# A change to a kernel

A Trainium2 kernel in Tile for eight cores. Each change is traced through the code before it is run; then its result is given, and at the end why.

## The inputs

From the reference program:

~~~python
kernel_name = 'mk_macaron_d1_jaxref_r8_72aaf0'
_drawn_inputs = setup_float32
def setup_float32(seed: int=0):
    np.random.seed(seed)
    _w = jnp.asarray
    def _L0_attn_setup():
        import jax, jax.numpy as jnp
        import numpy as np
        N_HEADS = 16
        ROPE_BASE = 10000.0
        def _rope(x):
            B, L, H, Dh = x.shape
            half = Dh // 2
            inv_freq = 1.0 / ROPE_BASE ** (jnp.arange(0, half, dtype=jnp.float32) / half)
            ang = jnp.arange(L, dtype=jnp.float32)[:, None] * inv_freq[None, :]
            cos = jnp.concatenate([jnp.cos(ang), jnp.cos(ang)], axis=-1).astype(x.dtype)
            sin = jnp.concatenate([jnp.sin(ang), jnp.sin(ang)], axis=-1).astype(x.dtype)
            cos = cos[None, :, None, :]
            sin = sin[None, :, None, :]
            x1, x2 = (x[..., :half], x[..., half:])
            rot = jnp.concatenate([-x2, x1], axis=-1)
            return x * cos + rot * sin
        key = jax.random.key(0)
        k1, k2, k3 = jax.random.split(key, 3)
        B, L, D = (2, 256, 128)
        x = jax.random.normal(k1, (B, L, D), dtype=jnp.float32)
        w_qkv = jax.random.normal(k2, (3 * D, D), dtype=jnp.float32) * D ** (-0.5)
        w_out = jax.random.normal(k3, (D, D), dtype=jnp.float32) * D ** (-0.5)
        return {'x': x, 'w_qkv': w_qkv, 'w_out': w_out}
    _L0_attn_in = _L0_attn_setup()
    def _L0_ffn_setup():
        import jax, jax.numpy as jnp
        import numpy as np
        B, S, D, E, F = (2, 256, 128, 14, 256)
        key = jax.random.key(0)
        k = jax.random.split(key, 4)
        h = jax.random.normal(k[0], (B, S, D), dtype=jnp.float32)
        router_w = jax.random.normal(k[1], (D, E), dtype=jnp.float32) * 0.02
        w1 = jax.random.uniform(k[2], (E, D, F), dtype=jnp.float32, minval=-1.0, maxval=1.0) * float(np.sqrt(6.0 / D))
        w2 = jax.random.uniform(k[3], (E, F, D), dtype=jnp.float32, minval=-1.0, maxval=1.0) * float(np.sqrt(6.0 / F))
        b1 = jnp.zeros((E, F), dtype=jnp.float32)
        b2 = jnp.zeros((E, D), dtype=jnp.float32)
        return {'h': h, 'router_w': router_w, 'w1': w1, 'b1': b1, 'w2': w2, 'b2': b2}
    _L0_ffn_in = _L0_ffn_setup()
    _d = {'L0_attn_x': _L0_attn_in['x'], 'L0_attn_w_qkv': _L0_attn_in['w_qkv'], 'L0_attn_w_out': _L0_attn_in['w_out'], 'L0_ffn_router_w': _L0_ffn_in['router_w'], 'L0_ffn_w1': _L0_ffn_in['w1'], 'L0_ffn_b1': _L0_ffn_in['b1'], 'L0_ffn_w2': _L0_ffn_in['w2'], 'L0_ffn_b2': _L0_ffn_in['b2']}
    _x0 = _d['L0_attn_x']
    _d['L0_attn_x'] = jax.random.normal(jax.random.fold_in(jax.random.key(0), 1), (4, 1024, 128), dtype=_x0.dtype)
    del _x0
    return _d
def setup_float32(seed=0):
    import zlib
    import numpy as np
    out = dict(_drawn_inputs(seed))
    spreads = {'L0_ffn_b1': (0.0, 0.711), 'L0_ffn_b2': (0.0, 0.684)}
    factors = {}
    for name, (base, spread) in spreads.items():
        noise = np.random.default_rng([zlib.crc32(name.encode()), seed]).standard_normal(out[name].shape)
        drawn = base * np.exp(spread * noise) if base else spread * noise
        out[name] = jnp.asarray(drawn.astype(out[name].dtype))
    for name, factor in factors.items():
        out[name] = (out[name] * factor).astype(out[name].dtype)
    return out
def setup_inputs():
    return {k: jnp.asarray(v).astype(jnp.bfloat16) for k, v in setup_float32(0).items()}
~~~

## The kernel

This version passes the check below.

~~~python
from contextlib import nullcontext
from functools import partial
import numpy as np
import ml_dtypes
import concourse.tile as tile
from concourse import mybir
import concourse.bass as bass
from concourse.libnrt import (
    PhysicalAddress,
    get_dma_mask_from_physical,
    logical_to_physical_core_id,
)
BF = mybir.dt.bfloat16
F32 = mybir.dt.float32
U32 = mybir.dt.uint32
AF = mybir.ActivationFunctionType
OP = mybir.AluOpType
ENG = mybir.EngineType
NE = 14
SCALE = 8.0 ** -0.5
SAFE = 64.0
def input_shard_spec():
    return {"L0_attn_x": (("core_a", "core_b"), "hbm", None)}
def _tables():
    p = np.arange(128)
    d = p % 8
    inv = 1.0 / 10000.0 ** (np.arange(4, dtype=np.float32) / 4.0)
    ang = np.arange(1024, dtype=np.float32)[:, None] * inv[None, :].astype(np.float32)
    perm = (4 * np.arange(128)[None, :] + np.arange(4)[:, None]).reshape(-1)
    perm = np.concatenate([perm, 512 + perm])
    c, s = np.cos(ang)[perm], np.sin(ang)[perm]
    cos = c[:, d % 4].T
    sin = s[:, d % 4].T
    tab = np.zeros((2, 128, 1024), np.float32)
    for h in range(2):
        tab[h, :, :512] = cos[:, h * 512 : h * 512 + 512]
        tab[h, :, 512:] = sin[:, h * 512 : h * 512 + 512]
    cf = np.zeros((128, 176), np.float32)
    cf[:, :14] = np.arange(14)[None, :]
    cf[:, 160:] = p[:, None] // 8 == np.arange(16)[None, :]
    cf[:, 18:22] = -0.5
    cf[:, 22] = np.e
    cf[:, 32:160] = np.eye(128)
    cb = np.eye(128).astype(np.float32)
    sel = np.zeros((NE, NE, 128), np.float32)
    for e in range(NE):
        sel[e, e, :] = 1.0
    bf = ml_dtypes.bfloat16
    blk = p[:, None] // 8 == p[None, :] // 8
    blob = np.concatenate([cf.view(bf), cb.astype(bf), blk.astype(bf)], axis=1)
    return tab.astype(bf), blob, sel.astype(bf)
def kernel(tc, ins, outs):
    nc = tc.nc
    x_in, out = ins["L0_attn_x"], outs[0]
    tab_np, cb_np, sel_np = _tables()
    tab_d = nc.inline_tensor(tab_np, name="rope_tab")
    cb_d = nc.inline_tensor(cb_np, name="const_bf16")
    sel_d = nc.inline_tensor(sel_np, name="const_sel")
    pid = nc.sync.partition_id()
    with (
        tc.sbuf_pool(name="const", bufs=1) as cp,
        tc.sbuf_pool(name="work", bufs=2) as wp,
        tc.sbuf_pool(name="probs", bufs=8) as prp,
        tc.psum_pool(name="ps", bufs=1) as pp,
    ):
        x0 = cp.tile([128, 4, 128], BF, name="x0")
        nc.sync.dma_start(out=x0[:], in_=x_in[0].rearrange("(p t) d -> p t d", t=4))
        cblob = cp.tile([128, 608], BF, name="cblob")
        nc.scalar.dma_start(out=cblob[:], in_=cb_d[:, :])
        w1 = cp.tile([128, NE, 256], BF, name="w1")
        nc.sync.dma_start(out=w1[:], in_=ins["L0_ffn_w1"][:, :, :].rearrange("e d f -> d e f"))
        rw = cp.tile([128, NE], BF, name="rw")
        nc.scalar.dma_start(out=rw[:], in_=ins["L0_ffn_router_w"][:, :])
        sel = cp.tile([NE, NE, 128], BF, name="sel")
        nc.scalar.dma_start(out=sel[:], in_=sel_d[:, :, :])
        biasw = cp.tile([128, 384], BF, name="bias")
        bias = biasw[:NE]
        wq = cp.tile([128, 4, 128], BF, name="wq")
        nc.scalar.dma_start(
            out=wq[:, :3], in_=ins["L0_attn_w_qkv"][:, :].rearrange("(c p) d -> p c d", p=128)
        )
        nc.scalar.dma_start(out=wq[:, 3], in_=ins["L0_attn_w_out"][:, :])
        w2 = cp.tile([128, NE, 2, 128], BF, name="w2")
        nc.sync.dma_start(
            out=w2[:], in_=ins["L0_ffn_w2"][:, :, :].rearrange("e (p c) d -> p e c d", c=2)
        )
        tab = cp.tile([128, 1024], BF, name="tab")
        nc.sync.dma_start(
            out=tab[:], in_=tab_d[bass.ds(pid % 2, 1), :, :].rearrange("o p f -> p (o f)")
        )
        cf = cblob[:, :352].bitcast(F32)
        ident = cblob[:, 352:480]
        blk = cblob[:, 480:]
        identf = cf[:, 32:160]
        iota = cf[:, :NE]
        neghalf = cf[:, 18:22]
        w1v = w1[:].rearrange("d e (f c) -> d e c f", c=2)
        b1v = bias[:, :256].rearrange("e (f c) -> e c f", c=2)
        b2v = bias[:, 256:]
        b1w = biasw[:, :256].rearrange("e (f c) -> e c f", c=2)
        warm = cp.tile([128, 512], BF, name="warm")
        nc.vector.memset(warm[:], 0.0)
        def keep_warm(k, tag="acc", bufs=1):
            pz = pp.tile([128, 512], F32, tag=tag, name="pz", bufs=bufs)
            for _ in range(k):
                nc.tensor.matmul(pz[:], warm[:, :128], warm[:], start=True, stop=True)
        vaug = cp.tile([128, 8, 4, 4, 32], BF, name="vaug")
        vflat = vaug[:].rearrange("p k i (w jj) c -> p k (i w) jj c", jj=2)
        nc.gpsimd.memset(vaug[:, :4], 0.0)
        nc.vector.memset(vaug[:, 4:], 0.0)
        nc.vector.memset(biasw[:], 0.0)
        onew = cp.tile([128, 1, 128], BF, name="onew")
        nc.vector.memset(onew[:], 0.0)
        nc.gpsimd.dma_start(out=bias[:, :256], in_=ins["L0_ffn_b1"][:, :])
        nc.gpsimd.dma_start(out=bias[:, 256:], in_=ins["L0_ffn_b2"][:, :])
        wT = cp.tile([128, 6, 128], BF, name="wT")
        def prep_weights():
            pw = pp.tile([128, 4, 128], BF, tag="o", name="pw")
            for c in range(4):
                nc.tensor.transpose(pw[:, c], wq[:, c], ident)
            nc.scalar.copy(wT[:, :4], pw[:])
            for c in range(2):
                src = wT[:, c].rearrange("p (h t u) -> p h t u", t=2, u=4)
                dst = wT[:, 4 + c].rearrange("p (h t u) -> p h t u", t=2, u=4)
                nc.gpsimd.tensor_scalar(dst[:, :, 0], src[:, :, 1], -1.0, 1.0, op0=OP.mult, op1=OP.mult)
                nc.gpsimd.tensor_copy(dst[:, :, 1], src[:, :, 0])
        relaxed = [False]
        lastpow = [None]
        ended = []
        busy = set()
        def layernorm(xs, T):
            st = wp.tile([128, T, 6], F32, tag=f"st{T}", name="st")
            mv = wp.tile([128, T, 2], F32, tag=f"mv{T}", name="mv")
            for t in range(T):
                nc.vector.bn_stats(st[:, t], xs[:, t])
            for t in range(T):
                nc.vector.bn_aggr(mv[:, t], st[:, t])
            ve = wp.tile([128, T], F32, tag=f"ve{T}", name="ve")
            nc.vector.tensor_scalar(ve[:], mv[:, :, 1], 1e-5, None, op0=OP.add)
            rs = wp.tile([128, T], F32, tag=f"rs{T}", name="rs")
            lastpow[0] = nc.gpsimd.tensor_tensor(rs[:], ve[:], neghalf[:, :T], op=OP.pow)
            yield
            if relaxed[0]:
                yield
            h = wp.tile([128, T, 128], BF, tag=f"h{T}", name="h")
            for t in range(T):
                nc.vector.tensor_scalar(
                    h[:, t], xs[:, t], mv[:, t, 0:1], rs[:, t : t + 1], op0=OP.subtract, op1=OP.mult
                )
            return h
        def transposed(h, T, key):
            ps = pp.tile([128, T, 128], BF, tag="m", name="psT")
            for t in range(T):
                nc.tensor.transpose(ps[:, t], h[:, t], ident)
            hT = wp.tile([128, T * 128], BF, tag=f"hT{key}", name="hT", bufs=4)
            nc.vector.tensor_copy(hT[:], ps[:].rearrange("p t n -> p (t n)"))
            return hT
        def front(xs, T, use_act, wide=False):
            n = T * 128
            h = yield from layernorm(xs, T)
            yield
            hT = transposed(h, T, f"f{T}")
            yield
            lg = pp.tile([128, T, 16], F32, tag="m", name="lg")
            for t in range(T):
                nc.tensor.matmul(lg[:, t, :NE], hT[:, t * 128 : t * 128 + 128], rw[:], start=True, stop=True)
            ls = wp.tile([128, T, NE], F32, tag=f"ls{T}", name="ls")
            mx = wp.tile([128, T, 8], F32, tag=f"mx{T}", name="mx")
            ix = wp.tile([128, T, 8], U32, tag=f"ix{T}", name="ix")
            oh = onew if wide else wp.tile([128, T, NE], BF, tag=f"oh{T}", name="oh")
            for t in range(T):
                nc.vector.max(mx[:, t], lg[:, t, :NE])
            for t in range(T):
                nc.vector.max_index(ix[:, t], mx[:, t], lg[:, t, :NE])
            ixf = wp.tile([128, T], F32, tag=f"ixf{T}", name="ixf")
            nc.vector.tensor_copy(ixf[:], ix[:, :, 0])
            for t in range(T):
                nc.vector.tensor_scalar(oh[:, t, :NE], iota, ixf[:, t : t + 1], None, op0=OP.is_equal)
            nc.vector.tensor_copy(ls[:], lg[:, :, :NE])
            yield
            if relaxed[0]:
                yield
            rows = 128 if wide else NE
            po = pp.tile([rows, n], BF, tag="m", name="po")
            for t in range(T):
                nc.tensor.transpose(po[:, t * 128 : t * 128 + 128], oh[:, t], ident)
            ohT = wp.tile([rows, n], BF, tag=f"ohT{T}{wide}", name="ohT", bufs=1 if wide else 4)
            nc.vector.tensor_copy(ohT[:], po[:])
            yield
            sh = wp.tile([128, T, NE], F32, tag=f"sh{T}", name="sh")
            nc.gpsimd.tensor_tensor(
                sh[:], ls[:], mx[:, :, 0:1].to_broadcast([128, T, NE]), op=OP.subtract
            )
            ex = wp.tile([128, T, NE], F32, tag=f"ex{T}", name="ex", bufs=4)
            if use_act:
                nc.scalar.activation(ex[:], sh[:], AF.Exp)
            else:
                nc.gpsimd.tensor_tensor(
                    ex[:], cf[:, 22:23].unsqueeze(1).to_broadcast([128, T, NE]), sh[:], op=OP.pow
                )
            return hT[:], ohT[:], ex
        def gate(ex, T):
            sm = wp.tile([128, T], F32, tag=f"sm{T}", name="sm", bufs=4)
            nc.vector.reduce_sum(sm[:], ex[:], axis=mybir.AxisListType.X)
            gw = wp.tile([128, T], F32, tag=f"gw{T}", name="gw", bufs=4)
            nc.vector.reciprocal(gw[:], sm[:])
            nc.vector.tensor_scalar(gw[:], gw[:], 0.5, None, op0=OP.mult)
            return gw
        def masks_by_dma(M, ohT, T):
            n = T * 128
            dr = tc.dram_tile([NE, n], BF)
            nc.sync.dma_start(out=dr[:, :], in_=ohT)
            nc.sync.dma_start(out=M, in_=dr.unsqueeze(0).to_broadcast([128, NE, n]))
        def hidden(T, tag):
            busy.add(tag)
            return pp.tile([128, 2, T * 128], F32, tag=tag, name="hid")
        def masks(T):
            return wp.tile([128, NE, T * 128], BF, tag=f"M{T}", name="M")
        def moe_up(T, hT, ohT, M, hid, per, lead=2, pool=0, late=False):
            n = T * 128
            xm = wp.tile([128, NE, n], BF, tag=f"xm{T}", name="xm")
            chunks = [range(e0, min(e0 + per, NE)) for e0 in range(0, NE, per)]
            def prepare(es):
                ee = slice(es[0], es[-1] + 1)
                eng = nc.gpsimd if es[0] < pool * per else nc.vector
                eng.tensor_tensor(
                    xm[:, ee], M[:, ee], hT.unsqueeze(1).to_broadcast([128, len(es), n]), op=OP.mult
                )
            def up(es):
                for e in es:
                    for c in range(2):
                        nc.tensor.matmul(
                            hid[:, c], w1v[:, e, c], xm[:, e], start=(e == 0 and c == 0), stop=False,
                            skip_group_check=True,
                        )
            for k in range(min(lead, len(chunks))):
                prepare(chunks[k])
            while late and not ended:
                yield
            for k in range(len(chunks)):
                yield 1
                if k + lead < len(chunks):
                    prepare(chunks[k + lead])
                up(chunks[k])
                if T == 1 and not late:
                    yield
            yield
            for c in range(2):
                nc.tensor.matmul(hid[:, c], b1v[:, c], ohT, start=False, stop=(c == 1), skip_group_check=True)
        def up_by_pe(T, cuts, hT, ohT, M, hid):
            n = T * 128
            xm = wp.tile([128, NE, n], BF, tag=f"xm{T}", name="xm")
            last = len(cuts) - 2
            def mask(k):
                e0, e1 = cuts[k], cuts[k + 1]
                pm = pp.tile([128, 4, n], F32, tag="S", name="pm", bufs=2)
                for e in range(e0, e1):
                    nc.tensor.matmul(pm[:, e - e0], sel[:, e], ohT, start=True, stop=True)
                nc.scalar.copy(M[:, e0:e1], pm[:, : e1 - e0])
            def mul(k):
                ee = slice(cuts[k], cuts[k + 1])
                nc.vector.tensor_tensor(
                    xm[:, ee], M[:, ee], hT.unsqueeze(1).to_broadcast([128, cuts[k + 1] - cuts[k], n]), op=OP.mult
                )
            def up(k):
                for e in range(cuts[k], cuts[k + 1]):
                    for c in range(2):
                        nc.tensor.matmul(
                            hid[:, c], w1v[:, e, c], xm[:, e], start=(e == 0 and c == 0), stop=False,
                            skip_group_check=True,
                        )
            mask(0)
            mask(1)
            yield
            mul(0)
            yield
            for k in range(last + 1):
                if k + 2 <= last:
                    mask(k + 2)
                if k == 0:
                    yield
                up(k)
                if k < last:
                    mul(k + 1)
                    yield
            for c in range(2):
                nc.tensor.matmul(hid[:, c], b1v[:, c], ohT, start=False, stop=(c == 1), skip_group_check=True)
        def moe_gelu(hid, T):
            g = wp.tile([128, 2, T * 128], BF, tag=f"g{T}", name="g")
            nc.scalar.activation(g[:], hid[:], AF.Gelu)
            busy.discard("hid")
            return g
        def moe_down(xs, T, res, ohTs, exs, M, g, on_act, pool=(), tag="o", bufs=1, step=None, gws=None, after=None, queue=None):
            n = T * 128
            per = T // len(ohTs)
            def bias2():
                for u, ohT in enumerate(ohTs):
                    s = slice(u * per * 128, (u + 1) * per * 128)
                    a = (ohT, b2v) if T == 1 else (b2v, ohT)
                    nc.tensor.matmul(po2[:, s], *a, start=False, stop=True, skip_group_check=True)
            def gates():
                gs = gws or [gate(ex, per) for ex in exs]
                return [gs[t // per][:, t % per : t % per + 1] for t in range(T)]
            gm = wp.tile([128, NE, 2, n], BF, tag=f"gm{T}", name="gm")
            po2 = pp.tile([128, n], F32, tag=tag, name="po2", bufs=bufs)
            busy.add("o")
            step = step or (2 if T == 2 else 4)
            chunks = [range(e0, min(e0 + step, NE)) for e0 in range(0, NE, step)]
            def masked(es):
                ee, ne = slice(es[0], es[-1] + 1), len(es)
                eng = nc.gpsimd if es[0] // step in pool else nc.vector
                eng.tensor_tensor(
                    gm[:, ee],
                    M[:, ee].unsqueeze(2).to_broadcast([128, ne, 2, n]),
                    g[:].unsqueeze(1).to_broadcast([128, ne, 2, n]),
                    op=OP.mult,
                )
            if queue is None:
                if 0 not in pool:
                    masked(chunks[0])
            else:
                queue += [partial(masked, es) for k, es in enumerate(chunks) if k not in pool]
            with tc.issue_after(after[0].ins) if after else nullcontext():
                for k in pool:
                    masked(chunks[k])
            for k, es in enumerate(chunks):
                yield 1
                if queue is not None:
                    while queue and queue[0].args[0][0] <= es[0]:
                        queue.pop(0)()
                elif k + 1 < len(chunks) and k + 1 not in pool:
                    masked(chunks[k + 1])
                for e in es:
                    for c in range(2):
                        first = e == 0 and c == 0
                        if T == 1:
                            nc.tensor.matmul(po2[:], gm[:, e, c], w2[:, e, c], start=first, stop=False, skip_group_check=True)
                        else:
                            nc.tensor.matmul(po2[:], w2[:, e, c], gm[:, e, c], start=first, stop=False, skip_group_check=True)
            gw = gates()
            bias2()
            if T == 1:
                nc.vector.scalar_tensor_tensor(
                    res[:, 0], po2[:], gw[0], xs[:, 0], op0=OP.mult, op1=OP.add
                )
                busy.discard("o")
                return
            yield
            oT = wp.tile([128, n], BF, tag=f"oT{T}", name="oT")
            if on_act:
                nc.scalar.copy(oT[:], po2[:])
            else:
                nc.vector.tensor_copy(oT[:], po2[:])
            busy.discard("o")
            yield
            pb = pp.tile([128, T, 128], BF, tag="m", name="pb")
            for t in range(T):
                nc.tensor.transpose(pb[:, t], oT[:, t * 128 : t * 128 + 128], ident)
            for t in range(T):
                nc.vector.scalar_tensor_tensor(
                    res[:, t], pb[:, t], gw[t], xs[:, t], op0=OP.mult, op1=OP.add
                )
        def run(g):
            while True:
                try:
                    next(g)
                except StopIteration as s:
                    return s.value
        x1 = cp.tile([128, 4, 128], F32, name="x1")
        qm = cp.tile([128, 16, 512], BF, name="qm")
        kvo = [cp.tile([128, 512], BF, name=f"kvo{g}") for g in range(2)]
        kvr = [cp.tile([128, 512], BF, name=f"kvr{g}") for g in range(2)]
        qs = {}
        def qkv(g):
            ts = slice(2 * g, 2 * g + 2)
            h2 = yield from layernorm(x1[:, ts], 2)
            yield
            hT = transposed(h2, 2, "a")
            yield
            tags = [dict(tag="S", bufs=2)] * 2 if g == 0 else [dict(tag="hid"), dict(tag="o")]
            pq = pp.tile([128, 2, 256], F32, name="pq", **tags[0])
            pr = pp.tile([128, 2, 256], F32, name="pr", **tags[1])
            for rot, t in ((4, pr), (0, pq)):
                for c in range(2):
                    nc.tensor.matmul(t[:, c], wT[:, (1 - c) + rot], hT[:], start=True, stop=True)
            pv = pp.tile([128, 2, 128], F32, tag="m", name="pv")
            for t in range(2):
                nc.tensor.matmul(pv[:, t], hT[:, t * 128 : t * 128 + 128], wT[:, 2], start=True, stop=True)
            rot = pr
            if g == 0:
                rot = wp.tile([128, 2, 256], BF, tag="rot", name="rot", bufs=1)
                nc.scalar.copy(rot[:], pr[:])
            nc.scalar.copy(kvo[g][:, 256:], pv[:].rearrange("p t d -> p (t d)"))
            yield
            s = slice(g * 256, g * 256 + 256)
            cos, sin = tab[:, s], tab[:, 512 + g * 256 : 768 + g * 256]
            a = wp.tile([128, 2, 256], BF, tag="ra", name="ra")
            b = wp.tile([128, 2, 256], BF, tag="rb", name="rb")
            nc.vector.tensor_tensor(a[:], pq[:], cos.unsqueeze(1).to_broadcast([128, 2, 256]), op=OP.mult)
            nc.vector.tensor_tensor(b[:], rot[:], sin.unsqueeze(1).to_broadcast([128, 2, 256]), op=OP.mult)
            nc.vector.tensor_tensor(kvo[g][:, :256], a[:, 0], b[:, 0], op=OP.add)
            q = wp.tile([128, 256], BF, tag="q", name="q")
            nc.vector.tensor_tensor(q[:], a[:, 1], b[:, 1], op=OP.add)
            qs[g] = q
            def separate(j):
                for h in range(j, 16, 4):
                    nc.vector.tensor_scalar(qm[:, h, s], q[:], cf[:, 160 + h : 161 + h], None, op0=OP.mult)
            separate(0)
            expand_v(kvo[g], 2 * g)
            exchange(g)
            expand_v(kvr[g], 2 * g + 1)
            for j in range(1, 4):
                yield
                separate(j)
        def expand_v(src, slot):
            v = src[:, 256:].rearrange("p (t iw jj d) -> p t iw jj d", t=2, iw=8, jj=2)
            for jj in range(2):
                nc.gpsimd.tensor_copy(
                    vflat[:, 2 * slot : 2 * slot + 2, :, jj, 16 * jj : 16 * jj + 8], v[:, :, :, jj]
                )
        def phys(logical):
            return PhysicalAddress.from_phys(logical_to_physical_core_id(logical))
        def hop(arm, rank):
            base = arm.logical - arm.logical % 8
            dst = phys(base + rank)
            return dst, get_dma_mask_from_physical(arm.pa.phys, dst.phys)
        def exchange(g):
            with tc.collective(
                replica_groups=[list(range(8))], shared_outs=[kvr[g][:]], sems=1, stream=f"x{g}"
            ) as cc:
                (rs,) = cc.sems
                for arm in tc.SwitchCoreId([ENG.Pool], n=128):
                    dst, mask = hop(arm, arm.logical % 8 ^ 1)
                    cc.remote_dma(
                        kvr[g][:], kvo[g][:], remote_sem=rs, pid=dst.pnc, routing_id=dst.rid,
                        dma_engine_mask=mask,
                    )
                    cc.wait_inc(rs, mask.bit_count(), acquire=[kvr[g][:]])
        def both(main, side):
            side = list(side)
            for _ in main:
                for g in list(side):
                    try:
                        next(g)
                    except StopIteration:
                        side.remove(g)
            return side
        def alternate(*gens):
            both(gens[0], gens[1:])
            for g in gens[1:]:
                run(g)
        class Result:
            def __init__(self, g):
                self.g, self.v = g, None
            def __iter__(self):
                self.v = yield from self.g
        def dummy(func):
            d = wp.tile([128, 1], F32, tag="dummy", name="dummy")
            nc.scalar.activation(d[:], cf[:, 22:23], func)
        order = tc.manual_schedule(engines={ENG.PE, ENG.Activation, ENG.DVE})
        order.__enter__()
        ts = [slice(0, 2), slice(2, 4)]
        dummy(AF.Gelu)
        keep_warm(9)
        fr = [Result(front(x0[:, ts[g]], 2, False)) for g in range(2)]
        f0, f1 = (iter(f) for f in fr)
        next(f0)
        next(f1)
        for jj in range(2):
            nc.vector.memset(vflat[:, :, :, jj, 16 * jj + 8 : 16 * jj + 9], 1.0)
        next(f0)
        next(f0)
        keep_warm(3)
        next(f1)
        next(f0)
        keep_warm(1)
        next(f1)
        keep_warm(2)
        next(f0)
        run(f0)
        hT0, ohT0, ex0 = fr[0].v
        M0, M1 = masks(2), masks(2)
        hid0 = hidden(2, "hid")
        keep_warm(2)
        next(f1)
        i0 = up_by_pe(2, [0, 2, 4, 8, 12, 14], hT0, ohT0, M0, hid0)
        next(i0)
        next(i0)
        keep_warm(3)
        next(f1)
        run(f1)
        masks_by_dma(M1[:], fr[1].v[1], 2)
        next(i0)
        keep_warm(1)
        run(i0)
        hT1, ohT1, ex1 = fr[1].v
        g0 = moe_gelu(hid0, 2)
        prep_weights()
        d0 = moe_down(x0[:, ts[0]], 2, x1[:, ts[0]], [ohT0], [ex0], M0, g0, True, pool=(6,))
        next(d0)
        hid1 = hidden(2, "acc")
        i1 = moe_up(2, hT1, ohT1, M1[:], hid1, 2, lead=3, pool=3)
        next(i1)
        for _ in range(8):
            next(d0)
        first = qkv(0)
        next(i1)
        run(d0)
        next(first)
        for _ in range(3):
            next(i1)
        next(first)
        run(i1)
        g1 = moe_gelu(hid1, 2)
        next(first)
        def second():
            yield from moe_down(x0[:, ts[1]], 2, x1[:, ts[1]], [ohT1], [ex1], M1, g1, False, pool=(5, 6))
            yield from qkv(1)
        sec = second()
        next(sec)
        next(first)
        dummy(AF.Exp)
        keep_warm(6)
        next(first)
        x2 = cp.tile([128, 4, 128], F32, name="x2")
        xo = cp.tile([128, 4, 128], BF, name="xo")
        kts = []
        for g in range(2):
            for src in (kvo[g], kvr[g]):
                kts += [src[:, :128], src[:, 128:256]]
        side = []
        crowded = [False]
        latest = [None]
        def attention():
            pend = []
            accs = {}
            for t0, T, keys, key_acc, off, done in phases:
                QB = T * 128
                nk = 512 // QB
                qs = slice(t0 * 128, t0 * 128 + QB)
                for k0 in range(keys[0], keys[1], nk):
                    for j in range(4):
                        pts = []
                        for ih in range(2):
                            sp = pp.tile([128, 2, nk, QB], F32, tag="S", name="sp", bufs=2)
                            for kk in range(nk):
                                for i2 in range(2):
                                    i = ih * 2 + i2
                                    r = slice(32 * i, 32 * i + 32) if crowded[0] else slice(0, 128)
                                    nc.tensor.matmul(
                                        sp[:, i2, kk], kts[k0 + kk][r], qm[r, 4 * i + j, qs],
                                        start=True, stop=True,
                                    )
                            pt = prp.tile([128, 2, nk, QB], BF, tag="pt", name="pt")
                            latest[0] = nc.scalar.activation(pt[:], sp[:], AF.Exp, scale=SCALE)
                            pts.append(pt)
                            if ih == 0:
                                yield
                        if len(pend) == 2 or not crowded[0]:
                            while pend:
                                pend.pop(0)()
                        fresh = key_acc not in accs
                        if fresh:
                            accs[key_acc] = pp.tile([128, 2, QB], F32, tag="acc", name="acc")
                        a = accs[key_acc][:, :, off : off + QB]
                        end = done if k0 + nk == keys[1] and j == 3 else None
                        pend.append(partial(weigh, a, pts, k0, j, nk, fresh, t0, T, end))
                        yield
            keep_warm(1, "S", 2)
            for p in pend:
                p()
        def weigh(acc, pts, k0, j, nk, fresh, t0, T, done):
            for kk in range(nk):
                for i in range(4):
                    r = slice(32 * i, 32 * i + 32)
                    nc.tensor.matmul(
                        acc[r, j // 2], vaug[:, k0 + kk, i, j], pts[i // 2][:, i % 2, kk],
                        start=fresh and kk == 0, stop=done is not None and kk == nk - 1,
                        skip_group_check=True,
                    )
            if done is not None:
                of = wp.tile([128, 2, T * 128], F32, tag=f"of{T}", name="of")
                nc.vector.tensor_copy(of[:], acc)
                side.append(chain(normalise(of, t0, T), done))
        def normalise(of, t0, T):
            yield
            while not settled:
                yield
            pt_ = pp.tile([128, T, 2, 128], F32, tag="m", name="ptT")
            for t in range(T):
                for w in range(2):
                    nc.tensor.transpose(pt_[:, t, w], of[:, w, t * 128 : t * 128 + 128], identf)
            rc = wp.tile([128, T, 2, 8], F32, tag=f"rc{T}", name="rc")
            nc.vector.reciprocal(rc[:], pt_[:].rearrange("p t w (h c) -> p t w h c", c=16)[:, :, :, :, 8])
            ot = wp.tile([128, T, 128], BF, tag=f"ot{T}", name="ot")
            for t in range(T):
                pt5 = pt_[:, t].rearrange("p w (i jj c) -> p w i jj c", i=4, jj=2)
                o5 = ot[:, t].rearrange("p (i w jj d) -> p i w jj d", i=4, w=2, jj=2)
                rc5 = rc[:, t].rearrange("p w (i jj) -> p w i jj", jj=2)
                for w in range(2):
                    nc.vector.tensor_tensor(
                        o5[:, :, w], pt5[:, w, :, :, :8],
                        rc5[:, w].unsqueeze(3).to_broadcast([128, 4, 2, 8]), op=OP.mult,
                    )
            yield
            pa = pp.tile([128, T, 128], BF, tag="m", name="pa")
            for t in range(T):
                nc.tensor.transpose(pa[:, t], ot[:, t], ident)
            at = wp.tile([128, T, 128], BF, tag=f"at{T}", name="at")
            nc.vector.tensor_copy(at[:], pa[:])
            yield
            pj = pp.tile([128, T, 128], F32, tag="m", name="pj")
            for t in range(T):
                nc.tensor.matmul(pj[:, t], at[:, t], wT[:, 3], start=True, stop=True)
            nc.vector.tensor_tensor(x2[:, t0 : t0 + T], pj[:], x1[:, t0 : t0 + T], op=OP.add)
            if t0 < 2:
                nc.vector.copy_predicated(x2[:, t0], unsafe[:].to_broadcast([128, 128]), x2s[:, t0])
        class Early:
            M = hid = None
            ohTs, gws = [None, None], [None, None]
            def tile(self, t):
                hT, ohT, ex = yield from front(x2[:, t : t + 1], 1, True)
                self.ohTs[t] = ohT
                if self.M is None:
                    self.M, self.hid = masks(2), hidden(2, "hid")
                s = slice(t * 128, t * 128 + 128)
                masks_by_dma(self.M[:, :, s], ohT, 1)
                for _ in range(3):
                    yield
                self.gws[t] = gate(ex, 1)
                for _ in range(4):
                    yield
                yield from moe_up(1, hT, ohT, self.M[:, :, s], self.hid[:, :, s], 4)
        bound = cp.tile([128, 6], F32, name="bound")
        unsafe = cp.tile([128, 1], U32, name="unsafe")
        x2s = cp.tile([128, 4, 128], F32, name="x2s")
        ones = cp.tile([128, 128], BF, name="ones")
        nc.gpsimd.memset(x2s[:], 0.0)
        nc.gpsimd.memset(ones[:], 1.0)
        def squares(*srcs):
            sq = wp.tile([128, 2, 256], BF, tag="sq", name="sq", bufs=3)
            for n, src in enumerate(srcs):
                nc.gpsimd.tensor_tensor(sq[:, n], src, src, op=OP.mult)
            return sq[:, : len(srcs)]
        def largest(sq, cols):
            n = sq.shape[1]
            ps = pp.tile([128, 2, 256], F32, tag="m", name="psn")
            mm = nc.tensor.matmul(
                ps[:, :n].rearrange("p n c -> p (n c)"), blk, sq.rearrange("p n c -> p (n c)"),
                start=True, stop=True,
            )
            return mm, nc.vector.reduce_max(cols, ps[:, :n], axis=mybir.AxisListType.X)
        def guard():
            while 0 not in qs:
                yield
            qk0 = squares(qs[0][:], kvo[0][:, :256])
            r0 = squares(kvr[0][:, :256])
            for _ in range(6):
                yield
            largest(qk0, bound[:, 0:2])
            yield
            largest(r0, bound[:, 2:3])
            while 1 not in qs:
                yield
            qk1 = squares(qs[1][:], kvo[1][:, :256])
            r1 = squares(kvr[1][:, :256])
            for _ in range(4):
                yield
            near = [*largest(qk1, bound[:, 3:5]), latest[0]]
            for eng, inst in zip((ENG.PE, ENG.DVE, ENG.Activation), near):
                with tc.issue_after(inst.ins):
                    tc.mark_branch_hint_location("exact", hint=0, engines=[eng])
            yield
            yield
            largest(r1, bound[:, 5:6])
            yield
            m = wp.tile([128, 2], F32, tag="m2", name="m2")
            nc.vector.tensor_tensor(m[:, 0:1], bound[:, 0:1], bound[:, 3:4], op=OP.max)
            nc.vector.tensor_tensor(m[:, 1:2], bound[:, 1:2], bound[:, 2:3], op=OP.max)
            for c in (4, 5):
                nc.vector.tensor_tensor(m[:, 1:2], m[:, 1:2], bound[:, c : c + 1], op=OP.max)
            nc.vector.tensor_tensor(m[:, 0:1], m[:, 0:1], m[:, 1:2], op=OP.mult)
            ok = wp.tile([128, 1], BF, tag="ok", name="ok")
            nc.vector.tensor_scalar(ok[:], m[:, 0:1], (SAFE / SCALE) ** 2, None, op0=OP.is_le)
            yield
            yield
            pc = pp.tile([128, 1], F32, tag="m", name="pc")
            nc.tensor.matmul(pc[:], ones[:], ok[:], start=True, stop=True)
            nc.vector.tensor_scalar(unsafe[:], pc[:], 127.5, None, op0=OP.is_lt)
            yield
            yield
            yield
            flag = nc.values_load(
                unsafe[0:1, 0:1], engines=[ENG.PE, ENG.Activation, ENG.DVE], min_val=0, max_val=1
            )
            yield
            with tc.If(flag, label="exact"):
                exact()
            settled.append(True)
        settled = []
        qmf = qm[:].rearrange("p h n -> p (h n)")
        def exact():
            sp = pp.tile([128, 4, 256], F32, tag="S", name="spx", bufs=2)
            pT = pp.tile([128, 8, 128], BF, tag="S", name="pTx", bufs=2)
            po = pp.tile([128, 64, 8], F32, tag="m", name="pox")
            pr = wp.tile([128, 8, 128], BF, tag="prx", name="prx", bufs=1)
            pc = wp.tile([128, 8, 128], BF, tag="pcx", name="pcx", bufs=1)
            vx = wp.tile([128, 8, 128], BF, tag="vx", name="vx", bufs=1)
            mx = wp.tile([128, 2], F32, tag="mxx", name="mxx", bufs=1)
            sums = wp.tile([128, 2, 64], F32, tag="sumx", name="sumx", bufs=1)
            o = wp.tile([128, 64, 8], BF, tag="ox", name="ox", bufs=1)
            at = wp.tile([128, 128], BF, tag="atx", name="atx", bufs=1)
            spf, prf = (a[:].rearrange("p n c -> p (n c)") for a in (sp, pr))
            vx4 = vx[:].rearrange("p k (a jj d) -> p k a jj d", jj=2, d=8)
            pof, of = (a[:].rearrange("p n c -> p (n c)") for a in (po, o))
            te, ve, ac = nc.tensor, nc.vector, nc.scalar
            with tc.tile_critical(sync_engine=ENG.DVE, name="exact"):
                sem = tc.alloc_semaphore("exact", fresh=True)
                done = 0
                def step(eng, base, *insts):
                    nonlocal done
                    eng.wait_ge(sem, base + done)
                    for inst in insts[:-1]:
                        inst()
                    insts[-1]().then_inc(sem, 1)
                    done += 1
                step(ve, 0, *[
                    partial(ve.tensor_copy, vx4[:, :, :, jj], vflat[:, :, :, jj, 16 * jj : 16 * jj + 8])
                    for jj in range(2)
                ])
                with nc.Fori(0, 64, 1, engines=[ENG.PE, ENG.Activation, ENG.DVE]) as i:
                    h, t = i % 16, i // 16
                    b = i * 7
                    step(te, b, *[
                        partial(
                            te.matmul, sp[:, k], qmf[:, bass.ds(h * 512 + t * 128, 128)], src[:, :256],
                            start=True, stop=True,
                        )
                        for k, src in enumerate((kvo[0], kvr[0], kvo[1], kvr[1]))
                    ])
                    step(ve, b, partial(ve.reduce_max, mx[:, 0:1], spf, axis=mybir.AxisListType.X))
                    step(ve, b, partial(ve.tensor_scalar, mx[:, 1:2], mx[:, 0:1], -SCALE, None, op0=OP.mult))
                    step(ac, b, partial(
                        ac.activation, prf, spf, AF.Exp, bias=mx[:, 1:2], scale=SCALE,
                        accum_out=sums[:, 0, bass.ds(i, 1)],
                    ))
                    step(te, b, *[partial(te.transpose, pT[:, k], pr[:, k], ident) for k in range(8)])
                    step(ve, b, partial(ve.tensor_copy, pc[:], pT[:]))
                    step(te, b, *[
                        partial(
                            te.matmul, pof[:, bass.ds(i * 8, 8)], pc[:, k], vx[:, k, bass.ds(h * 8, 8)],
                            start=k == 0, stop=k == 7,
                        )
                        for k in range(8)
                    ])
                done = 1 + 64 * 7
                step(ve, 0, partial(ve.reciprocal, sums[:, 1], sums[:, 0]))
                step(ve, 0, partial(
                    ve.tensor_tensor, o[:], po[:], sums[:, 1].unsqueeze(2).to_broadcast([128, 64, 8]), op=OP.mult
                ))
                for t in range(4):
                    step(te, 0, partial(te.transpose, pT[:, 0], of[:, t * 128 : t * 128 + 128], ident))
                    step(ve, 0, partial(ve.tensor_copy, at[:], pT[:, 0]))
                    step(te, 0, partial(te.matmul, sp[:, 0, :128], at[:], wT[:, 3], start=True, stop=True))
                    step(ve, 0, partial(ve.tensor_tensor, x2s[:, t], sp[:, 0, :128], x1[:, t], op=OP.add))
                step(ve, 0, partial(ve.tensor_copy, x1[:, 2:4], x2s[:, 2:4]))
                step(ve, 0, partial(ve.memset, qm[:, :, 256:], 0.0))
                for jj in range(2):
                    step(ve, 0, partial(ve.memset, vflat[:, :, :, jj, 16 * jj : 16 * jj + 8], 0.0))
        bx = wp.tile([128, NE, 256], BF, tag="xm2", name="bx")[:, :8]
        bxv = bx.rearrange("e k (f c) -> e k c f", c=2)
        early = Early()
        third = {}
        def third_up():
            hT, ohT, ex = yield from front(x2[:, 2:3], 1, True)
            M = masks(1)
            masks_by_dma(M[:], ohT, 1)
            gw = gate(ex, 1)
            for _ in range(4):
                yield
            hid = hidden(1, "o")
            third.update(hid=hid, M=M, ohT=ohT, gw=gw)
            yield from moe_up(1, hT, ohT, M[:], hid, 4, lead=4, pool=2, late=True)
        def third_down():
            g = moe_gelu(third["hid"], 1)
            yield from moe_down(
                x2[:, 2:3], 1, xo[:, 2:3], [third["ohT"]], None, third["M"], g, False, pool=range(7), step=2,
                gws=[third["gw"]], after=lastpow,
            )
        queue = []
        def early_down():
            g = moe_gelu(early.hid, 2)
            yield
            yield from moe_down(
                x2[:, 0:2], 2, xo[:, 0:2], early.ohTs, None, early.M, g, True, pool=(4, 5), tag="acc", step=1,
                gws=early.gws, queue=queue,
            )
        def last():
            hT, ohT, ex = yield from front(x2[:, 3:4], 1, False, wide=True)
            M, hid = masks(1), hidden(1, "hid")
            xm = wp.tile([128, NE, 128], BF, tag="xm1", name="xm")
            gm = wp.tile([128, NE, 2, 128], BF, tag="gm1", name="gm")
            cuts = [0, 4, 8, 12, 14]
            parts = [slice(a, b) for a, b in zip(cuts, cuts[1:])]
            hx = [None, None]
            def apart():
                return pp.tile([128, 8, 128], F32, tag="S", name="hx", bufs=2)
            def mask(k):
                e0, ne = cuts[k], cuts[k + 1] - cuts[k]
                pm = pp.tile([128, 4, 128], F32, tag="mS"[k % 2], name="pm", bufs=1 + k % 2)
                for e in range(ne):
                    col = ident[:, e0 + e : e0 + e + 1].to_broadcast([128, 128])
                    nc.tensor.matmul(pm[:, e], col, ohT, start=True, stop=True)
                nc.scalar.copy(M[:, parts[k]], pm[:, :ne])
            def mul(out, k, *shape):
                ne = cuts[k + 1] - cuts[k]
                m, v = M[:, parts[k]], hT if not shape else g[:]
                if shape:
                    m = m.unsqueeze(2)
                nc.vector.tensor_tensor(
                    out[:, parts[k]], m.to_broadcast([128, ne, *shape, 128]),
                    v.unsqueeze(1).to_broadcast([128, ne, *shape, 128]), op=OP.mult,
                )
            def bias_apart(k):
                for e in range(4):
                    for c in range(2):
                        nc.tensor.matmul(
                            hx[k][:, 2 * e + c], bxv[:, 4 * k + e, c], ohT, start=(e % 2 == 0 and c == 0), stop=False,
                            skip_group_check=True,
                        )
            def up(k):
                for e in range(cuts[k], cuts[k + 1]):
                    for c in range(2):
                        if k < 2:
                            out, start = hx[k][:, 2 * (e - cuts[k]) + c], False
                        else:
                            out, start = hid[:, c], e == cuts[2] and c == 0
                        nc.tensor.matmul(out, w1v[:, e, c], xm[:, e], start=start, stop=k < 2, skip_group_check=True)
            def gelu_apart(k):
                nc.scalar.activation(gm[:, parts[k]], hx[k][:].rearrange("p (e c) n -> p e c n", c=2), AF.Gelu)
            def down(k):
                for e in range(cuts[k], cuts[k + 1]):
                    for c in range(2):
                        nc.tensor.matmul(
                            po2[:], gm[:, e, c], w2[:, e, c], start=(e == 0 and c == 0), stop=False,
                            skip_group_check=True,
                        )
            mask(0)
            mask(1)
            hx[0] = apart()
            bias_apart(0)
            yield
            mul(xm, 0)
            yield
            mask(2)
            mask(3)
            yield
            up(0)
            gelu_apart(0)
            mul(xm, 1)
            yield
            po2 = pp.tile([128, 128], F32, tag="S", name="po2", bufs=2)
            hx[1] = apart()
            bias_apart(1)
            up(1)
            gelu_apart(1)
            mul(xm, 2)
            yield
            up(2)
            mul(xm, 3)
            yield
            up(3)
            for c in range(2):
                nc.tensor.matmul(hid[:, c], b1w[:, c], ohT, start=False, stop=(c == 1), skip_group_check=True)
            g = moe_gelu(hid, 1)
            yield
            mul(gm, 2, 2)
            mul(gm, 3, 2)
            gw = gate(ex, 1)
            down(0)
            down(1)
            yield
            down(2)
            yield
            down(3)
            nc.tensor.matmul(po2[:], ohT, biasw[:, 256:], start=False, stop=True, skip_group_check=True)
            nc.vector.scalar_tensor_tensor(
                xo[:, 3], po2[:], gw[:, 0:1], x2[:, 3], op0=OP.mult, op1=OP.add
            )
        def chain(*gens):
            for g in gens:
                yield from g
        allx = [cp.tile([128, 7, 256], BF, name=f"allx{p}") for p in range(2)]
        outv = out[:, :, :].rearrange("b (h p t) d -> p (b h) (t d)", h=2, t=4)
        def gather(p):
            xof = xo[:, 2 * p : 2 * p + 2].rearrange("p t d -> p (t d)")
            cols = slice(256 * p, 256 * p + 256)
            with tc.collective(
                replica_groups=[list(range(8))], shared_outs=[allx[p][:]], sems=1, stream=f"gather{p}"
            ) as cc:
                (rs,) = cc.sems
                for arm in tc.SwitchCoreId([ENG.Pool], n=128):
                    rank = arm.logical % 8
                    if rank != 0:
                        dst, mask = hop(arm, 0)
                        cc.remote_dma(
                            allx[p][:, rank - 1], xof, remote_sem=rs, pid=dst.pnc, routing_id=dst.rid,
                            dma_engine_mask=mask,
                        )
                    else:
                        cc.wait_entry_barrier(synchronizes=[])
                        base = arm.logical
                        tot = 0
                        for r in range(1, 8):
                            tot += get_dma_mask_from_physical(phys(base + r).phys, arm.pa.phys).bit_count()
                        cc.wait_inc(rs, tot, acquire=[allx[p][:]])
            if p == 0:
                nc.sync.dma_start(out=outv[:, 0, cols], in_=xof)
                nc.sync.dma_start(out=outv[:, 1:8, cols], in_=allx[p][:])
            else:
                nc.sync.dma_start(out=outv[:, 0, cols], in_=xof)
                nc.sync.dma_start(out=outv[:, 1:5, cols], in_=allx[p][:, :4])
                nc.scalar.dma_start(out=outv[:, 5:8, cols], in_=allx[p][:, 4:])
        relaxed[0] = True
        def blank():
            with tc.issue_after(lastpow[0].ins):
                for p in range(2):
                    nc.gpsimd.memset(allx[p][:], 0.0)
            for k in range(0, 8, 2):
                yield
                nc.vector.tensor_tensor(
                    bx[:, k : k + 2], biasw[:, :256].unsqueeze(1).to_broadcast([128, 2, 256]),
                    ident[:, k : k + 2].unsqueeze(2).to_broadcast([128, 2, 256]), op=OP.mult,
                )
            yield
        phases = [
            (0, 2, (0, 4), "a", 0, None),
            (0, 1, (4, 8), "a", 0, early.tile(0)),
            (1, 1, (4, 8), "a", 128, early.tile(1)),
            (2, 1, (0, 8), "b", 0, third_up()),
            (3, 1, (0, 8), "c", 0, last()),
        ]
        side += [first, sec, chain(guard(), blank())]
        weight = {}
        for _ in attention():
            total = 0
            for g in list(side):
                w = weight.get(id(g), 0)
                if total + w <= 1:
                    total += w
                    try:
                        weight[id(g)] = next(g) or 0
                    except StopIteration:
                        side.remove(g)
            crowded[0] = total >= 1
        relaxed[0] = False
        end = side.pop()
        ended.append(True)
        fill = dict(E=early_down(), T=third_down(), L=chain(*side))
        steps = "WEL ELD LD LLLWD DDTEE DEEE DEEET T DDDEEE D DEE EE . E TTT TT T".split()
        for n, _ in enumerate(end):
            for c in steps[n] if n < len(steps) else "E":
                if c == "W":
                    keep_warm(2, "S", 2)
                elif c == "D":
                    if queue:
                        queue.pop(0)()
                elif c != ".":
                    next(fill[c], None)
        for g in fill.values():
            run(g)
        order.__exit__(None, None, None)
        gather(0)
        gather(1)
~~~

## The check

Each version is built for the chip and then run in the instruction-level simulator with its race detector on. The run must end, and the outputs must be finite and agree with the reference within bounds. A version can fail by a data race, a semaphore race, a deadlock, NaN or inf, wrong values, a read of memory that it has not written, or a refusal by the build. The simulator fills memory that was never written with NaN and refuses most reads of bytes that still belong to an earlier tile. Tile gives a tile its slot at its first write; tiles of one tag take their slots in the order in which the code first writes them, while other ready work may be reordered; a deadlock over slots is found when the kernel is built.

## Change 1, to the kernel above

~~~diff
--- before.py
+++ after.py
@@ -235,7 +235,7 @@
                         )
             for k in range(min(lead, len(chunks))):
                 prepare(chunks[k])
-            while late and not ended:
+            for _ in range(3 if late else 0):
                 yield
             for k in range(len(chunks)):
                 yield 1
@@ -957,7 +957,7 @@
         end = side.pop()
         ended.append(True)
         fill = dict(E=early_down(), T=third_down(), L=chain(*side))
-        steps = "WEL ELD LD LLLWD DDTEE DEEE DEEET T DDDEEE D DEE EE . E TTT TT T".split()
+        steps = "WELL ELLD LLD LLLLWD DDTEE DEEE DEEET T DDDEEE D DEE EE . E TTT TT T".split()
         for n, _ in enumerate(end):
             for c in steps[n] if n < len(steps) else "E":
                 if c == "W":
~~~

### Trace

1. Hunk 1, `moe_up`: `while late and not ended: yield` becomes `for _ in range(3 if late else 0): yield`. Only `third_up` passes `late=True`; its accumulator is `hidden(1, "o")`, one PSUM bank. Hunk 2, `steps`: the first four words become "WELL ELLD LLD LLLLWD". L counts go from 1, 1, 1, 3 (6) to 2, 2, 2, 4 (10). No shape, semaphore or tag changes.

2. Calls after the late wait. `per=4` over 14 experts gives chunks 0-3, 4-7, 8-11, 12-13, and `lead=4` prepares all four beforehand. From the late wait the calls give: `yield 1` for k=0; up(0), k=1; up(1), k=2; up(2), k=3; up(3), plain yield; bias and stop. That is 6 calls, which is the old L count exactly.

3. Does `third_up` now enter the `yield 1` part during attention, setting `crowded` or starving another generator? Phase 4, `(3, 1, (0, 8), "c", ...)`, has nk=4, so 2 x 4 x 2 = 16 loop bodies. Phase 3's last `weigh` can be flushed at the earliest between bodies 1 and 2, so the chain gets at most 15 calls.

4. Counting them, with `settled` already set: call 1 is the first yield of `normalise`; 2 ends at pt_/ot; 3 at pa; 4 does pj and stops in `layernorm`; 5 is its relaxed yield; 6 follows h; 7 follows the transpose; 8 follows the router; 9 is the relaxed yield; 10 follows ohT; 11 reaches the first of the four yields in `third_up`; 12 to 14 the others; 15 allocates hid, prepares and stops at late yield 1. So no `yield 1` is met inside attention. Weights stay 0, `crowded` is unchanged and the attention stream is emitted as before.

5. Is L long enough that the bias matmuls precede the GELU in `third_down`? `fill["T"]` first runs at step 4, "DDTEE". From late yield 1 (15 calls made): late 2, late 3, then the six of step 2, so 8. From the last yield of `third_up` (14 calls made): late 1, 2, 3, then 6, so 9.

6. A later chain, or other generators left ahead of it in `side`, would need more. The old version needed everything finished in 6 L calls, otherwise its `moe_gelu(third["hid"], 1)` would have been emitted before the bias. The new wait adds at most 3 calls to any such position, since the old wait fell through once `ended` was filled. Hence at most 9, against 10 available, all by step 3. Surplus calls return through `next(fill[c], None)`.

7. Run by hand from 15: step 0 makes late 2 and 3; step 1 makes k=0 and up(0); step 2 up(1) and up(2); step 3 up(3), then bias, with two spare. From 14: late 1, 2; late 3, k=0; up(0), up(1); up(2), up(3), bias, one spare. `third.update(...)` has run before T in both.

8. PSUM bank "o". The earlier users (`pw`, both `po2`, `pr` of `qkv(1)`) belong to `sec` or before. The next user is the `po2` of `third_down`, first written after the GELU reads hid. hid is [128, 2, 128] fp32, 1 KiB in one bank; e=0, c=0 starts, and c=1 overwrites cleared bits, the behaviour the Trainium skill's PSUM page gives for one `first_mm` per bank. Interleaved matmuls go to "S", "m", "hid" or "acc", so no second start clears those bits.

9. Could the moved matmuls block the tensor queue for ever? They read `xm`, made from `M` by DMA and by Pool and DVE multiplies, all emitted before the late yields. None of those depends on a later matmul of `last()`. The xm1 order remains early 0, early 1, third, last over two slots; the new L calls cannot precede `prepare`.

10. E and D letters. Step 0 still has one E, step 1 one E and one D, step 2 one D, step 3 W and D. `queue` is filled by the second E before the first D pops it. `last()` first writes its "hid" tile long after the early GELU in step 0.

11. Weighing: the riskiest access is the GELU read of third hid before its last accumulation; it is closed by 9 calls at most against 10 L letters before T. Bank, slot and queue suspicions close too. The forecast is a pass.

Verdict before the run: it passes the check (chance of passing: 94 in 100).

### Result

The version passed the check.

## Why change 1 passed

A near version deadlocked:

~~~text
concourse.bass_interp.DeadlockException: Deadlock detected!
Tile po2_2740 (needed by I-2781, InstMatmult from kernel.py::337) is waiting for a slot of tag 'o' of pool 'ps' (bufs=1); all of that tag's slots are held by hid_2645.
If the tiles on a line above must be live at the same time, raise bufs= for their tag or give some of them another tag.
Core 0, ins I-2782, InstMatmult from kernel.py::337 deadlocked waiting for instruction I-2781, InstMatmult from kernel.py::337 to start in instruction I-2782
Core 0, ins I-2783, InstMatmult from kernel.py::337 deadlocked waiting for instruction I-2782, InstMatmult from kernel.py::337 to start in instruction I-2783
[cut]
~~~

From that version to this one:

~~~diff
--- before.py
+++ after.py
@@ -958,5 +958,5 @@
         ended.append(True)
         fill = dict(E=early_down(), T=third_down(), L=chain(*side))
-        steps = "WEL ELD LD LLLWD DDTEE DEEE DEEET T DDDEEE D DEE EE . E TTT TT T".split()
+        steps = "WELL ELLD LLD LLLLWD DDTEE DEEE DEEET T DDDEEE D DEE EE . E TTT TT T".split()
         for n, _ in enumerate(end):
             for c in steps[n] if n < len(steps) else "E":
~~~

The fragile place is the gap between the last matmul into `hid = hidden(1, "o")` and the first matmul into the `po2` of `third_down`. Both tiles take tag "o", which has one slot in pool "ps", and `manual_schedule` keeps PE in emission order. If `po2` is emitted first, it waits for `hid` to be released, while `hid` still has accumulations queued behind it on PE.

In this version, 8 or 9 L calls finish `third_up`: two or three remaining late yields plus six for the chunks and bias. "WELL ELLD LLD LLLLWD" supplies 10 before the first T, in "DDTEE".

The near version had the same three late yields but only 6 L letters. From the position the trace derives, late yields 2 and 3, k=0, up(0), up(1) and up(2) use them up. up(3) and the bias matmuls are then left to the final `run(g)` over `fill.values()`, where L comes after E and T. This matches the message: `po2_2740` waits for tag 'o', "all of that tag's slots are held by hid_2645". The PE matmuls behind I-2781 wait in turn. The code settles which tiles these are: `hidden(1, "o")` in `third_up` is the only `hid` in tag "o", and line 337, counted on from the hunk header at 235, is the `T == 1` matmul into `po2` in `moe_down`, which only `third_down` reaches. The deciding rule comes from the code (`bufs=1` and emission order) and from the message.

On a chip. No chip run of this version is shown, and a pass in the simulator leaves that open.

The trace in hindsight. The forecast was right. Steps 2, 5 and 7 decided it: 6 calls after the late wait, 8 or 9 with the remaining late yields, 10 letters before T. Step by step, none is false. Step 6 named the GELU emitted ahead of the bias as the danger, and step 8 saw the next user of tag "o". The near run shows the same shortfall surfacing as a slot deadlock. Step 4 assumed `settled` was already set; the bound in step 6, taken from the passing kernel, covers that guess. The pass settles that 10 letters suffice; it does not show which starting position holds.

To carry over. When a generator driven by a hand-written step string gains yields, recount its calls against the letters before the next user of its single PSUM slot. Any matmul left over is emitted behind that user on PE and can close a slot cycle.
